# A change to a kernel

A Trainium2 kernel in raw Bass. Each change is traced through the code before it is run; then its result is given, and at the end why.

## The inputs

The reference program's inputs, by name, type and shape:

~~~text
x: float32 [4096, 128]
adj: float32 [4096, 4096]
L0_gnn_kernel: float32 [128, 128]
L0_gnn_bias: float32 [128]
L0_gnn_beta: float32 [4096]
L0_ffn_Wr: float32 [128, 64]
L0_ffn_br: float32 [64]
L0_ffn_W1: float32 [64, 128, 256]
L0_ffn_b1: float32 [64, 256]
L0_ffn_W2: float32 [64, 256, 128]
L0_ffn_b2: float32 [64, 128]
~~~

## The kernel

This version passes the check below. Parts that the changes do not touch are left out, as marked.

~~~python
from contextlib import ExitStack
import numpy as np
import concourse.bass as bass
from concourse import mybir
ALU = mybir.AluOpType
ACT = mybir.ActivationFunctionType
AX_X = mybir.AxisListType.X
F32 = mybir.dt.float32
F32R = mybir.dt.float32r
BF16 = mybir.dt.bfloat16
I32 = mybir.dt.int32
U32 = mybir.dt.uint32
P = 128
N = 4096
D = 128
H = 256
E = 64
K = 2
EPS = 1e-5
HC = H // P
TILES = N // P
GT = 4
NT = 2 * GT
GN = GT * P
TILES_OF = (4, 4, 4, 4, 4, 4, 4, 2, 1, 1)
GROUPS = len(TILES_OF)
FIRST_TILE = tuple(sum(TILES_OF[:g]) for g in range(GROUPS))
FULL = TILES_OF.index(2)
CJ = 4
CHUNKS = TILES // CJ
ROW = D + 4
ANSWER = D
PAD_DMAS = 8
PAD_RUN = 8
PAD_BLOCKS = P // PAD_RUN // PAD_DMAS
PADS = ((0, 0, 1, 0, 1, 0, 0, 1), (0, 1, 0, 1, 1, 1, 1, 0))
EXPERT_ROWS = N
NO_ANSWER = 1 << 20
SKIP = 1 << 21
B1_COL = H + HC * D
B2_COL = B1_COL + HC
WCOLS = B2_COL + 1
QUAD = 4
SLOTS = 8
SP_SLOTS = 4
BUFS, DEEP = 2, 4
LIST_BANK = 3
EARLY = 2 * SLOTS
REST_CAP = N * K // P + E
OCTETS = (EARLY + REST_CAP) // SLOTS
FIRST_SPLITS = (5, 6)
SPLITS = tuple((g, k) for g in range(GROUPS)
               for k in (FIRST_SPLITS if g == 0 else range(7) if g < FULL else range(3) if g == FULL else ()))
PARTS = 3
RING = 5
BATCHES = ((4, 4), (8, 4), (12, 8), (20, 8), (28, 4), (0, 4))
X_BEFORE = (1, 3, 4, 6)
OUT_CH = 4
OUT_STEPS = TILES // OUT_CH
def batch_of(j):
    return next(b for b, (first, count) in enumerate(BATCHES) if first <= j < first + count)
def half_made(b):
    return sum(count // 2 for _, count in BATCHES[:b])
def dve_half(b):
    first, count = BATCHES[b]
    return range(first, first + count // 2)
def act_half(b):
    first, count = BATCHES[b]
    return range(first + count // 2, first + count)
def z_made(j):
    b = batch_of(j)
    if j in dve_half(b):
        return "dve", half_made(b) + j - dve_half(b)[0] + 1
    return "act", half_made(b) + j - act_half(b)[0] + 1
def chunks_of(g):
    return CHUNKS * TILES_OF[g] // GT
def tiles_in_chunk(g):
    return TILES // chunks_of(g)
def chunk_order(g):
    own = FIRST_TILE[g] // tiles_in_chunk(g)
    return [k for k in range(chunks_of(g)) if k != own] + [own]
def chunk_no(g, k):
    return CHUNKS // GT * FIRST_TILE[g] + k
def group_and_chunk(n):
    g = next(g for g in range(GROUPS) if n < chunk_no(g, chunks_of(g)))
    return g, n - chunk_no(g, 0)
def is_split(g, k):
    return (g, k) in SPLITS
def split_no(g, k):
    return SPLITS.index((g, k))
def chunk_of_split(m):
    return chunk_no(*SPLITS[m])
def slot_of(g, k):
    return (chunk_no(g, k) + 1) % RING
def landed(g, k):
    return 16 * (chunk_no(g, k) // RING + 1)
def buffer_of(g):
    return FIRST_TILE[g] // GT % 2
def tiles_of(g):
    start = FIRST_TILE[g] % GT
    return range(start, start + TILES_OF[g])
def span_of(g):
    return slice(tiles_of(g)[0], tiles_of(g)[-1] + 1)
def columns_of(g):
    return slice(tiles_of(g)[0] * P, (tiles_of(g)[-1] + 1) * P)
def all_scattered(g):
    return sum(TILES_OF[h] for h in range(g + 1) if buffer_of(h) == buffer_of(g)) * K * 16
def lone_wait(eng, semaphore, value, passed):
    eng.wait_ge(semaphore, value)
    eng.sem_inc(passed, 1)
class Steps:
    def __init__(self, eng, sem):
        self.eng, self.sem, self.n = eng, sem, 0
    def after(self, instruction):
        instruction.then_inc(self.sem, 1)
        self.n += 1
        self.eng.wait_ge(self.sem, self.n)
def program(nc, x, adj_t, gnn_w, gnn_b, beta, wr, br, w_pack, out):
    rows = nc.dram_tensor("dispatched_rows", [E * EXPERT_ROWS, ROW], F32).ap()
    y_tok = nc.dram_tensor("expert_answers", [N * K, D], F32).ap()
    with ExitStack() as ctx:
        def sb(name, shape, dt=F32):
            return ctx.enter_context(nc.sbuf_tensor(name, shape, dt))
        def sem(name):
            return ctx.enter_context(nc.semaphore(name))
        def psum(name, cols):
            return ctx.enter_context(nc.psum_tensor(name, [P, cols], F32))
# ... lines 128 to 138 left out
        xt_ps = [rank_bank, spare_bank]
        up_ps = agg_ps
        down_ps = [pair[:, 0:512], pair[:, 512:1024], turn_ps[:], logit_bank[:]]
        last_ps = logit_bank
# ... lines 143 to 157 left out
        before = sb("before", [P, P], BF16)
# ... lines 159 to 208 left out
        table = sb("table", [2, P], I32)
        early_table = sb("early_table", [1, EARLY], I32)
        capped = sb("capped", [P, E])
        handled = sb("handled", [P, E])
# ... lines 213 to 218 left out
        def in_ring(cols, pattern, **sizes):
            nonlocal taken
            taken += cols
            assert taken <= RING * CJ * GN
            return ring[:, taken - cols:taken].rearrange(pattern, **sizes)
        w_sb = in_ring(SLOTS * WCOLS, "p (s c) -> p s c", s=SLOTS)
        xin = in_ring(SLOTS * ROW, "p (s c) -> p s c", s=SLOTS)
        xt_sb = sb("xt_sb", [P, 2, P])
        h_sb = in_ring(DEEP * HC * P, "p (b c t) -> p b c t", b=DEEP, c=HC)
        y_sb = in_ring(SLOTS * D, "p (s f) -> p s f", s=SLOTS)
        ans = sb("ans", [P, SLOTS], I32)
# ... lines 230 to 281 left out
        tile_in = [sem(f"tile_in{s}") for s in range(SLOTS)]
        x_turned = sem("x_turned")
        xt_ready = sem("xt_ready")
        up_done = sem("up_done")
        h_ready = sem("h_ready")
        down_done = sem("down_done")
        y_ready = sem("y_ready")
        y_out = [sem(f"y_out{s}") for s in range(SLOTS)]
        y_back = [sem(f"y_back{c}") for c in range(OUT_STEPS)]
        gates_done = sem("gates_done")
# ... lines 292 to 294 left out
        def quads_in_use(eng):
            return eng.value_load(table[1:2, 0:1], min_val=REST_CAP // 2 // QUAD, max_val=(EARLY + REST_CAP) // QUAD)
        def load_starts(engine, starts, first, tiles):
            return nc.values_load_multi_w_load_instructions(
                starts[0:1, bass.ds(first, tiles)], engines=[engine], min_val=0, max_val=E * EXPERT_ROWS - P)[1]
        def wait_full_scattered(eng):
            eng.wait_ge(scattered[buffer_of(FULL - 1)], all_scattered(FULL - 1))
            eng.wait_ge(scattered[buffer_of(FULL - 2)], all_scattered(FULL - 2))
        def wait_all_scattered(eng):
            eng.wait_ge(scattered[buffer_of(FULL - 1)], all_scattered(FULL - 1))
            eng.wait_ge(scattered[buffer_of(GROUPS - 1)], all_scattered(GROUPS - 1))
        def load_weights(eng, start, s):
            eng.dma_start(w_sb[:, s], w_pack[bass.ds(start // EXPERT_ROWS, 1)].rearrange("a p c -> (a p) c")).then_inc(tile_in[s], 16)
        def load_rows(eng, start, s):
            eng.dma_start(xin[:, s], rows[bass.ds(start, P), :]).then_inc(tile_in[s], 16)
        def load_tile(eng, start, s):
            load_weights(eng, start, s)
            load_rows(eng, start, s)
        def ahead(eng, turn, half, quads, steps):
            start, end = half * QUAD, half * QUAD + QUAD
            alike = end - max(distance for distance, _ in steps)
            def run(tiles, with_next):
                for s in tiles:
                    for distance, step in steps:
                        n = s + distance
                        if n < end or with_next:
                            if n < SLOTS:
                                step(turn, n)
                            else:
                                step(turn + 1, n - SLOTS)
            run(range(start, alike), False)
            with eng.If(turn * 2 + (half + 1) < quads):
                run(range(alike, end), True)
            with eng.If(turn * 2 + (half + 1) >= quads):
                run(range(alike, end), False)
        def ahead_once(turn, s, steps):
            for distance, step in steps:
                n = s + distance
                step(turn + n // SLOTS, n % SLOTS)
        def down_bank(turn, s):
            if isinstance(turn, int) and turn == 0 and s == LIST_BANK:
                return 0
            return s % DEEP
        SP, ACTIVATION = mybir.EngineType.SP, mybir.EngineType.Activation
        def group(g):
            return slice(FIRST_TILE[g], FIRST_TILE[g] + TILES_OF[g])
        block = ctx.enter_context(nc.Block())
        @block.sync
        def _(sp):
            x_tiles = x.rearrange("(p t) f -> p t f", p=P)
            def load_x(b):
                first, count = BATCHES[b]
                sp.dma_start(x_sb[:, first:first + count], x_tiles[:, first:first + count]).then_inc(x_in[b], 16)
            load_x(0)
            def load_chunk(g, k):
                before_n = chunk_no(g, k) - RING
                if before_n >= 0:
                    before_g, before_k = group_and_chunk(before_n)
                    if is_split(before_g, before_k):
                        sp.wait_ge(lo_ready, split_no(before_g, before_k) + 1)
                    else:
                        sp.wait_ge(chunk_used, before_n + 1)
                s = slot_of(g, k)
                sp.dma_start(adj_sb[:, s], adj_t[chunk_no(g, chunk_order(g)[k])]).then_inc(adj_in[s], 16)
            for k in range(CHUNKS):
                load_chunk(0, k)
                if k < len(X_BEFORE) - 1:
                    for b in range(X_BEFORE[k], X_BEFORE[k + 1]):
                        load_x(b)
                if k == 1:
                    sp.wait_ge(bias_zero, 1)
                    sp.dma_start(gnn_w_sb[:], gnn_w).then_inc(params_in, 16)
                    sp.dma_start(beta_sb[:], beta).then_inc(params_in, 16)
                    sp.dma_start(gnn_b_sb[P - 1:P, :], gnn_b.partition_broadcast(1)).then_inc(params_in, 16)
                    sp.dma_start(wr_sb[:], wr).then_inc(params_in, 16)
                    sp.dma_start(br_sb[:], br.partition_broadcast(P)).then_inc(params_in, 16)
            sp.wait_ge(consts, 1)
            blocks = rows.rearrange("(e s r) c -> e s (r c)", e=E, r=PAD_RUN)
            padded = 0
            for g in range(1, GROUPS):
                for k in range(chunks_of(g)):
                    load_chunk(g, k)
                    for _ in range(PADS[g - 1][k] if g <= len(PADS) else 0):
                        start = padded // PAD_BLOCKS % 2 * E
                        sp.dma_start(blocks[:, padded:padded + PAD_BLOCKS],
                                     pad_rows[start:start + E, None, :].to_broadcast([E, PAD_BLOCKS, PAD_RUN * ROW])).then_inc(prefilled, 16)
                        padded += PAD_BLOCKS
            assert padded == P // PAD_RUN
            def next_tile(start, turn, s):
                sp.wait_ge(down_done, turn * SLOTS + (s + 1 + DEEP))
                load_tile(sp, start, s)
            sp.wait_ge(early_table_ready, 1)
            starts = load_starts(SP, early_table, 0, SLOTS)
            sp.wait_ge(chunk_used, chunk_no(GROUPS - 1, 0))
            for s in range(SLOTS):
                load_weights(sp, starts[s], s)
            wait_full_scattered(sp)
            for s in range(SLOTS):
                load_rows(sp, starts[s], s)
            starts = load_starts(SP, early_table, SLOTS, SP_SLOTS)
            for s in range(SP_SLOTS):
                next_tile(starts[s], 0, s)
            sp.wait_ge(table_ready, 1)
            quads = quads_in_use(sp)
            wait_all_scattered(sp)
            with sp.Fori(1, OCTETS - 1) as turn:
                with sp.If(turn * 2 + 2 < quads):
                    starts = load_starts(SP, table, turn * SLOTS + (SLOTS - EARLY), SP_SLOTS)
                    for s in range(QUAD):
                        next_tile(starts[s], turn, s)
                    with sp.If(turn * 2 + 3 < quads):
                        for s in range(QUAD, SP_SLOTS):
                            next_tile(starts[s], turn, s)
            for s in range(SLOTS):
                sp.wait_ge(y_out[s], ((quads + (1 if s < QUAD else 0)) // 2) * 16)
            answers = y_tok.rearrange("(p t k) f -> p t k f", p=P, k=K)
            for c in range(OUT_STEPS):
                sp.dma_start(y_in[:, c * OUT_CH:(c + 1) * OUT_CH], answers[:, c * OUT_CH:(c + 1) * OUT_CH]).then_inc(y_back[c], 16)
            for c in range(OUT_STEPS):
                sp.wait_ge(o_ready, c + 1)
                sp.dma_start(out.rearrange("(p t) f -> p t f", p=P)[:, c * OUT_CH:(c + 1) * OUT_CH],
                             x_sb[:, c * OUT_CH:(c + 1) * OUT_CH]).then_inc(stored, 16)
            sp.wait_ge(stored, 16 * OUT_STEPS)
        @block.gpsimd
        def _(pool):
            own = Steps(pool, pool_own)
            pool.memset(eps_sb[:], EPS).then_inc(eps_ready, 1)
            pool.memset(ones_b[:], 1.0).then_inc(ones_ready, 1)
            pool.memset(z_sb[:, :, D - 1:D], 1.0).then_inc(z_ones, 1)
            pool.memset(gnn_b_sb[:], 0.0).then_inc(bias_zero, 1)
            pool.memset(ident[:], 0.0)
            pool.memset(last_row[:], 0.0)
            pool.memset(before[:], 0.0)
            pool.memset(ones_f[:], 1.0)
            pool.memset(seen[:], 0.0)
            own.after(pool.memset(payload[:, :, :, :, ANSWER + 1:ROW], 0.0))
            pool.affine_select(out=ident[:], in_=ident[:], compare_op=ALU.not_equal, fill=1.0, base=0,
                               pattern=[[-1, P]], channel_multiplier=1)
            pool.affine_select(out=last_row[:], in_=last_row[:], compare_op=ALU.not_equal, fill=1.0, base=1 - P,
                               pattern=[[0, P]], channel_multiplier=1)
            pool.affine_select(out=before[:], in_=before[:], compare_op=ALU.is_ge, fill=1.0, base=0,
                               pattern=[[-1, P]], channel_multiplier=1)
            pool.iota(iota_e[:], [[1, E]], base=0, channel_multiplier=0, allow_small_or_imprecise_dtypes=True)
            pool.iota(iota_back[:], [[0, 1]], base=-P, channel_multiplier=1, allow_small_or_imprecise_dtypes=True)
            pool.iota(iota_part[:], [[0, 1]], base=0, channel_multiplier=1, allow_small_or_imprecise_dtypes=True)
            pool.iota(answer_tab[:], [[K, TILES], [1, K]], base=0, channel_multiplier=TILES * K,
                      allow_small_or_imprecise_dtypes=True)
            own.after(pool.memset(pad_rows[:], 0.0))
            pool.memset(pad_rows[:].rearrange("p (r c) -> p r c", r=PAD_RUN)[:, :, ANSWER:ANSWER + 1], float(NO_ANSWER))
            own.after(pool.tensor_copy(gnn_wd[:, D:D + 1], last_row[:, 0:1]))
            pool.sem_inc(consts, 1)
            def low_z(b):
                first, count = BATCHES[b]
                pool.wait_ge(z_hi_ready, b + 1)
                for t in range(first, first + count, GT):
                    quad = slice(t, t + GT)
                    pool.tensor_tensor(z_lo[:, quad, :], z_sb[:, quad, :], z_hi[:, quad, :].bitcast(F32),
                                       ALU.subtract).then_inc(z_lo_ready, 1)
            for b in range(len(BATCHES)):
                low_z(b)
            def dispatch(g):
                b, span = buffer_of(g), span_of(g)
                if g <= FULL:
                    if g >= 2:
                        pool.wait_ge(scattered[b], all_scattered(g - 2))
                    whole = slice(g * GT, g * GT + GT)
                    own.after(pool.tensor_copy(payload[:, b, :, :, ANSWER], answer_tab[:, whole, :]))
                pool.wait_ge(mask_ready, g + 1)
                if TILES_OF[g] == GT:
                    own.after(pool.tensor_tensor(more[:], mask[:, b, 0:2, :], mask[:, b, 2:4, :], ALU.add))
                    own.after(pool.tensor_tensor(more[:, 0, :], more[:, 0, :], more[:, 1, :], ALU.add))
                elif TILES_OF[g] == 2:
                    own.after(pool.tensor_tensor(more[:, 0, :], mask[:, b, span.start, :], mask[:, b, span.start + 1, :], ALU.add))
                pool.wait_ge(rank_done, g + 1)
                if g == FULL:
                    pool.wait_ge(early_total_done, 1)
                added = more[:, 0, :] if TILES_OF[g] > 1 else mask[:, b, span.start, :]
                pool.tensor_tensor(seen[:], seen[:], added, ALU.add).then_inc(seen_ready, 1)
                pool.wait_ge(prefilled, 16 * PAD_DMAS)
# ... lines 474 to 481 left out
            def scatter_answers(turn, s):
                lone_wait(pool, y_ready, turn * SLOTS + (s + 1 + DEEP), passed)
                pool.indirect_dma_start(y_tok, bass.IndirectOffsetOnAxis(ap=ans[:, s:s + 1], axis=0),
                                        y_sb[:, s, :], None, bounds_check=N * K - 1,
                                        oob_is_err=False).then_inc(y_out[s], 16)
            for s in range(SLOTS):
                scatter_answers(0, s)
            pool.wait_ge(table_ready, 1)
            quads = quads_in_use(pool)
            with pool.Fori(1, OCTETS) as turn:
                for half in range(2):
                    with pool.If(turn * 2 + half < quads):
                        for s in range(half * QUAD, half * QUAD + QUAD):
                            scatter_answers(turn, s)
        @block.scalar
        def _(act):
# ... lines 498 to 500 left out
            def root_z(b):
                first, count = BATCHES[b]
                act.wait_ge(var0, b + 1)
                nc.scalar.activation(root0[:, first:first + count], mv0[:, first:first + count, 1], ACT.Sqrt,
                                     bias=eps_sb[:]).then_inc(std0, 1)
            def make_z(b):
                act.wait_ge(shift0, b + 1)
                for t in act_half(b):
                    nc.scalar.activation(z_sb[:, t, 0:D - 1], x_sb[:, t, 0:D - 1], ACT.Identity,
                                         bias=shift0_sb[:, t:t + 1], scale=rstd0[:, t:t + 1]).then_inc(z_by_act, 1)
            def high_z(b):
                first, count = BATCHES[b]
                act.wait_ge(z_by_act, half_made(b + 1))
                act.wait_ge(z_by_dve, half_made(b + 1))
                nc.scalar.copy(z_hi[:, first:first + count, :], z_sb[:, first:first + count, :]).then_inc(z_hi_ready, 1)
            root_z(0)
            for b in range(len(BATCHES)):
                make_z(b)
                if b + 1 < len(BATCHES):
                    root_z(b + 1)
                high_z(b)
            def round_chunk(g, k):
                if not is_split(g, k):
                    return
                act.wait_ge(adj_in[slot_of(g, k)], landed(g, k))
                m = split_no(g, k)
                if m >= PARTS:
                    act.wait_ge(chunk_used, chunk_of_split(m - PARTS) + 1)
                nc.scalar.copy(high[:, m % PARTS], adj_sb[:, slot_of(g, k)]).then_inc(hi_ready, 1)
            def copy_agg(g):
                act.wait_ge(chunk_used, chunk_no(g, chunks_of(g)))
                nc.scalar.copy(agg_sb[:, columns_of(g)], agg_ps[g % 2][:, 0:TILES_OF[g] * P]).then_inc(agg_copied, 1)
            def root(g):
                act.wait_ge(var1, g + 1)
                nc.scalar.activation(std[:, span_of(g)], mv[:, span_of(g), 1], ACT.Sqrt, bias=eps_sb[:]).then_inc(std1, 1)
            def normalise(g):
                act.wait_ge(shift_ready, g + 1)
                if 2 <= g <= FULL:
                    act.wait_ge(scattered[buffer_of(g)], all_scattered(g - 2))
                for n, t in enumerate(tiles_of(g), FIRST_TILE[g]):
                    last = nc.scalar.activation(payload[:, buffer_of(g), t, :, 0:D],
                                                x_sb[:, n:n + 1, :].to_broadcast([P, K, D]), ACT.Identity,
                                                bias=shift[:, t:t + 1], scale=rstd[:, t:t + 1])
                last.then_inc(z1_ready, 1)
            def copy_z1t(g):
                act.wait_ge(z1_turned, g + 1)
                nc.scalar.copy(z1t[:, columns_of(g)], turn_ps[:, columns_of(g)]).then_inc(z1t_ready, 1)
            for k in FIRST_SPLITS:
                round_chunk(0, k)
            for k in range(PARTS):
                round_chunk(1, k)
            for g in range(1, FULL + 1):
                copy_agg(g - 1)
                round_chunk(g, 3)
                root(g - 1)
                round_chunk(g, 4)
                normalise(g - 1)
                round_chunk(g, 5)
                copy_z1t(g - 1)
                round_chunk(g, 6)
                for k in range(PARTS):
                    if g < FULL:
                        round_chunk(g + 1, k)
            for g in range(FULL, GROUPS):
                if g == GROUPS - 2:
                    act.wait_ge(early_list_turned, 1)
                    nc.scalar.copy(early_table[:], early_ps[0:1, E:E + EARLY]).then_inc(early_table_ready, 1)
                copy_agg(g)
                root(g)
                normalise(g)
                copy_z1t(g)
            act.wait_ge(early_table_ready, 1)
            act.wait_ge(diff_ready, 1)
            nc.scalar.activation(ex[:], diff[:], ACT.Exp).then_inc(ex_ready, 1)
            act.sem_inc(y_ready, DEEP)
            def copy_y(turn, s):
                act.wait_ge(down_done, turn * SLOTS + (s + 1 + DEEP))
                nc.scalar.copy(y_sb[:, s, :], down_ps[down_bank(turn, s)][:, 0:D]).then_inc(y_ready, 1)
            starts = load_starts(ACTIVATION, early_table, SLOTS + SP_SLOTS, SLOTS - SP_SLOTS)
            for s in range(SLOTS):
                copy_y(0, s)
                if s >= SP_SLOTS:
                    load_tile(act, starts[s - SP_SLOTS], s)
            act.wait_ge(table_ready, 1)
            quads = quads_in_use(act)
            wait_all_scattered(act)
            def copy_octet(turn):
                for half in range(2):
                    with act.If(turn * 2 + half < quads):
                        for s in range(half * QUAD, half * QUAD + QUAD):
                            copy_y(turn, s)
            with act.Fori(1, OCTETS - 1) as turn:
                with act.If(turn * 2 + 3 < quads):
                    starts = load_starts(ACTIVATION, table, turn * SLOTS + (SLOTS + SP_SLOTS - EARLY), SLOTS - SP_SLOTS)
                    for s in range(SLOTS):
                        copy_y(turn, s)
                        if s >= SP_SLOTS:
                            load_tile(act, starts[s - SP_SLOTS], s)
                with act.If(turn * 2 + 3 >= quads):
                    copy_octet(turn)
            copy_octet(OCTETS - 1)
            act.wait_ge(gates_done, 1)
            for c in range(OUT_STEPS):
                act.wait_ge(y_back[c], 16)
                for t in range(c * OUT_CH, (c + 1) * OUT_CH):
                    last = nc.scalar.activation(y_in[:, t, 1, :], y_in[:, t, 1, :], ACT.Identity, scale=gates[:, t, 1:2])
                last.then_inc(scaled, 1)
        @block.vector
        def _(dve):
            own = Steps(dve, dve_own)
            v = nc.vector
            def spread_x(b):
                first, count = BATCHES[b]
                dve.wait_ge(x_in[b], 16)
                for t in range(count):
                    last = v.bn_stats(stats0[:, b % 2, t, :], x_sb[:, first + t, :])
                own.after(last)
                for t in range(count):
                    last = v.bn_aggr(mv0[:, first + t, :], stats0[:, b % 2, t, :])
                last.then_inc(var0, 1)
            def make_z(b):
                first, count = BATCHES[b]
                tiles = slice(first, first + count)
                dve.wait_ge(std0, b + 1)
                own.after(v.reciprocal(rstd0[:, tiles], root0[:, tiles]))
                v.scalar_tensor_tensor(out=shift0_sb[:, tiles], in0=mv0[:, tiles, 0], scalar=-1.0, in1=rstd0[:, tiles],
                                       op0=ALU.mult, op1=ALU.mult).then_inc(shift0, 1)
                for t in dve_half(b):
                    v.tensor_scalar(z_sb[:, t, 0:D - 1], x_sb[:, t, 0:D - 1], mv0[:, t, 0:1], rstd0[:, t:t + 1],
                                    ALU.subtract, ALU.mult).then_inc(z_by_dve, 1)
            spread_x(0)
            for b in range(len(BATCHES)):
                if b + 1 < len(BATCHES):
                    spread_x(b + 1)
                make_z(b)
            def low_part(g, k):
                if not is_split(g, k):
                    return
                m = split_no(g, k)
                dve.wait_ge(hi_ready, m + 1)
                v.tensor_tensor(low[:, m % PARTS], adj_sb[:, slot_of(g, k)], high[:, m % PARTS].bitcast(F32),
                                ALU.subtract).then_inc(lo_ready, 1)
            def residual(g):
                dve.wait_ge(gnn_done, g + 1)
                if TILES_OF[g] == GT:
                    own.after(v.reciprocal(scale[:], gnn_ps[:, :, :, D]))
                else:
                    half, some = tiles_of(g)[0] // 2, slice(tiles_of(g)[0] % 2, tiles_of(g)[-1] % 2 + 1)
                    own.after(v.reciprocal(scale[:, half, some], gnn_ps[:, half, some, D]))
                for n, t in enumerate(tiles_of(g), FIRST_TILE[g]):
                    last = v.scalar_tensor_tensor(out=x_sb[:, n, :], in0=gnn_ps[:, t // 2, t % 2, 0:D],
                                                  scalar=scale[:, t // 2, t % 2:t % 2 + 1], in1=x_sb[:, n, :],
                                                  op0=ALU.mult, op1=ALU.add)
                own.after(last)
                for n, t in enumerate(tiles_of(g), FIRST_TILE[g]):
                    last = v.bn_stats(stats[:, t, :], x_sb[:, n, :])
                own.after(last)
                for t in tiles_of(g):
                    last = v.bn_aggr(mv[:, t, :], stats[:, t, :])
                last.then_inc(var1, 1)
            def shifts(g):
                dve.wait_ge(std1, g + 1)
                span = span_of(g)
                own.after(v.reciprocal(rstd[:, span], std[:, span]))
                v.scalar_tensor_tensor(out=shift[:, span], in0=mv[:, span, 0], scalar=-1.0, in1=rstd[:, span],
                                       op0=ALU.mult, op1=ALU.mult).then_inc(shift_ready, 1)
            def add_diag(g):
                k = chunks_of(g) - 1
                dve.wait_ge(adj_in[slot_of(g, k)], landed(g, k))
                chunk = adj_sb[:, slot_of(g, k), :].rearrange("p (u n) -> p u n", u=tiles_in_chunk(g))
                for t in range(TILES_OF[g]):
                    own_rows = chunk[:, (FIRST_TILE[g] + t) % tiles_in_chunk(g), t * P:(t + 1) * P]
                    n = FIRST_TILE[g] + t
                    v.scalar_tensor_tensor(out=own_rows, in0=ident[:], scalar=beta_sb[:, n:n + 1], in1=own_rows,
                                           op0=ALU.mult, op1=ALU.add).then_inc(diag_added, 1)
# ... lines 676 to 690 left out
            def place(g):
                dve.wait_ge(rank_done, g + 1)
                span = span_of(g)
                for k in range(K):
                    last = v.tensor_tensor(work[:, span, k, :], hot[:, span, k, :], rank_ps[:, span], ALU.mult)
                own.after(last)
                own.after(v.tensor_reduce(rank[:, span], work[:, span], AX_X, ALU.add))
                v.scalar_tensor_tensor(out=slot[:, buffer_of(g), span], in0=top_i[:, span, 0:K], scalar=float(EXPERT_ROWS),
                                       in1=rank[:, span], op0=ALU.mult, op1=ALU.add).then_inc(slots_ready, 1)
# ... lines 700 to 737 left out
                choose(g - 1)
                if g < FULL:
                    low_part(g + 1, 0)
                place(g - 1)
                if g < FULL:
                    low_part(g + 1, 1)
                    low_part(g + 1, 2)
            residual(FULL)
            shifts(FULL)
            add_diag(FULL + 1)
            list_early()
            choose(FULL)
            for g in range(FULL + 1, GROUPS):
                residual(g)
                if g + 1 < GROUPS:
                    add_diag(g + 1)
                    place(g - 1)
                    shifts(g)
                else:
                    shifts(g)
                    place(g - 1)
                choose(g)
            place(GROUPS - 1)
            v.tensor_tensor(diff[:], top[:, :, 1], top[:, :, 0], ALU.subtract).then_inc(diff_ready, 1)
            def list_counts():
                dve.wait_ge(total_done, 1)
                v.tensor_scalar(spare[:], last_ps[:, 0:E], float(-P), 0.0, ALU.add, ALU.max)
                own.after(v.tensor_scalar(cnt_i[:], last_ps[:, 0:E], float(P - 1), None, ALU.add))
                own.after(v.tensor_scalar(tiles_i[:], cnt_i[:], 7, None, ALU.logical_shift_right))
                own.after(v.tensor_copy(tiles_f[:], tiles_i[:]))
                own.after(v.tensor_tensor(tiles_f[:], tiles_f[:], handled[:], ALU.subtract))
            total = upto[:, E - 1:E]
            def list_totals():
                own.after(v.tensor_tensor_scan(upto[:], tiles_f[:], ones_f[:, 0:E], 0.0, ALU.add, ALU.mult))
                v.tensor_scalar(past[:], upto[:], iota_part[:], None, ALU.is_le)
                v.scalar_tensor_tensor(out=lw[:], in0=upto[:], scalar=iota_part[:], in1=upto[:], op0=ALU.is_le, op1=ALU.mult)
                v.tensor_tensor(in_use, iota_part[:], total, ALU.is_lt)
                own.after(v.tensor_scalar(q_i[:, 0:1], total, float(EARLY + QUAD - 1), None, ALU.add))
                v.tensor_scalar(q_i[:, 1:2], q_i[:, 0:1], 2, None, ALU.logical_shift_right)
                own.after(v.tensor_reduce(expert, past[:], AX_X, ALU.add))
            def list_experts():
                v.tensor_reduce(first, lw[:], AX_X, ALU.max)
                v.scalar_tensor_tensor(out=own_handled[:], in0=iota_e[:], scalar=expert, in1=handled[:], op0=ALU.is_equal, op1=ALU.mult)
                own.after(v.scalar_tensor_tensor(out=own_spare[:], in0=iota_e[:], scalar=expert, in1=spare[:], op0=ALU.is_equal, op1=ALU.mult))
                v.tensor_reduce(latest, own_spare[:], AX_X, ALU.add)
                own.after(v.tensor_reduce(held, own_handled[:], AX_X, ALU.add))
            def list_starts():
                own.after(v.tensor_tensor(base, first, held, ALU.subtract))
                own.after(v.tensor_scalar(wanted, iota_part[:], base, float(P), ALU.subtract, ALU.mult))
                own.after(v.tensor_tensor(taken_row, wanted, latest, ALU.min))
                own.after(v.scalar_tensor_tensor(out=start_row, in0=expert, scalar=float(EXPERT_ROWS), in1=taken_row,
                                                 op0=ALU.mult, op1=ALU.add))
                v.tensor_tensor(lst[:, 0:1], start_row, in_use, ALU.mult)
                v.tensor_copy(lst[:, 1:2], q_i[:, 1:2])
                own.after(v.tensor_tensor(again, wanted, taken_row, ALU.subtract))
                own.after(v.tensor_scalar(again, again, float(-P), in_use, ALU.add, ALU.mult))
                own.after(v.tensor_scalar(again_diag[:], ident[:], again, None, ALU.mult))
                dve.sem_inc(list_ready, 1)
            def list_to_tables():
                dve.wait_ge(list_turned, 1)
                v.tensor_copy(table[:], last_ps[0:2, 0:P]).then_inc(table_ready, 1)
                v.tensor_scalar(skip_tab[:, EARLY:EARLY + P], last_ps[:, P:2 * P], iota_back[:], float(SKIP), ALU.is_gt, ALU.mult).then_inc(skip_ready, 1)
            def make_gates():
                dve.wait_ge(ex_ready, 1)
                own.after(v.tensor_scalar(den[:], ex[:], 1.0, None, ALU.add))
                own.after(v.reciprocal(den[:], den[:]))
                v.tensor_copy(gates[:, :, 0], den[:])
                own.after(v.tensor_tensor(gates[:, :, 1], ex[:], den[:], ALU.mult))
                dve.sem_inc(gates_done, 1)
            dve.sem_inc(xt_ready, BUFS)
            dve.sem_inc(h_ready, BUFS)
            def copy_xt(turn, s):
                dve.wait_ge(x_turned, turn * SLOTS + (s + 1 + BUFS))
                dve.wait_ge(up_done, turn * SLOTS + (s + 1))
                v.tensor_copy(xt_sb[:, s % 2, :], xt_ps[s % 2][:, 0:P]).then_inc(xt_ready, 1)
            def relu(turn, s):
                if not isinstance(turn, int) or turn > 0:
                    dve.wait_ge(y_out[s], turn * 16)
                v.tensor_tensor(ans[:, s:s + 1], xin[:, s, ANSWER:ANSWER + 1],
                                skip_tab[:, bass.ds(turn * SLOTS + s, 1)], ALU.add)
                dve.wait_ge(up_done, turn * SLOTS + (s + 1 + BUFS))
                dve.wait_ge(down_done, turn * SLOTS + (s + 1))
                for c in range(HC):
                    last = v.tensor_scalar(h_sb[:, s % DEEP, c, :], up_ps[s % 2][:, c * P:(c + 1) * P],
                                           w_sb[:, s, B1_COL + c:B1_COL + c + 1], 0.0, ALU.add, ALU.max)
                last.then_inc(h_ready, 1)
            steps = [(1, relu), (3, copy_xt)]
            copy_xt(0, 0)
            copy_xt(0, 1)
            relu(0, 0)
            copy_xt(0, 2)
            for s in range(SLOTS):
                ahead_once(0, s, steps)
                if s == 0:
                    list_counts()
                if s == 1:
                    list_totals()
                if s == 2:
                    list_experts()
                if s == 3:
                    list_starts()
                if s == 5:
                    list_to_tables()
                if s == 6:
                    make_gates()
            dve.wait_ge(skip_ready, 1)
            dve.wait_ge(table_ready, 1)
            quads = quads_in_use(dve)
            with dve.Fori(1, OCTETS) as turn:
                for half in range(2):
                    with dve.If(turn * 2 + half < quads):
                        ahead(dve, turn, half, quads, steps)
            for c in range(OUT_STEPS):
                tiles = range(c * OUT_CH, (c + 1) * OUT_CH)
                dve.wait_ge(y_back[c], 16)
                for t in tiles:
                    last = v.scalar_tensor_tensor(out=x_sb[:, t, :], in0=y_in[:, t, 0, :], scalar=gates[:, t, 0:1],
                                                  in1=x_sb[:, t, :], op0=ALU.mult, op1=ALU.add)
                own.after(last)
                dve.wait_ge(scaled, c + 1)
                xs = x_sb[:, tiles[0]:tiles[-1] + 1, :]
                v.tensor_tensor(xs, xs, y_in[:, tiles[0]:tiles[-1] + 1, 1, :], ALU.add).then_inc(o_ready, 1)
        @block.tensor
        def _(pe):
            mm = nc.tensor.matmul
            def warm(products, where):
                for _ in range(products):
                    mm(where[:, 0:512], ones_b[:], ones_b[:, None, :].to_broadcast([P, GT, P]), start=True, stop=True)
            pe.wait_ge(ones_ready, 1)
            warm(14, spare_bank)
            pe.wait_ge(z_ones, 1)
            def gnn(g):
                if g > 0:
                    pe.wait_ge(var1, g)
                pe.wait_ge(wd_ready, 1)
                pe.wait_ge(agg_copied, g + 1)
                for t in tiles_of(g):
                    last = mm(gnn_ps[:, t // 2, t % 2, :], agg_sb[:, t * P:(t + 1) * P], gnn_wd[:], start=True, stop=True)
                last.then_inc(gnn_done, 1)
            def turn_z1(g):
                pe.wait_ge(z1_ready, g + 1)
                for t in tiles_of(g):
                    last = nc.tensor.transpose(turn_ps[:, t * P:(t + 1) * P], payload[:, buffer_of(g), t, 0, 0:D], ident[:])
                last.then_inc(z1_turned, 1)
            def router(g):
                pe.wait_ge(z1t_ready, g + 1)
                for t in tiles_of(g):
                    last = mm(logit_ps[:, t, :], z1t[:, t * P:(t + 1) * P], wr_sb[:], start=True, stop=True)
                last.then_inc(logits_done, 1)
            def ranks(g):
                pe.wait_ge(mask_ready, g + 1)
                if g > 0:
                    pe.wait_ge(seen_ready, g)
                span, count = span_of(g), TILES_OF[g]
                own = mask[:, buffer_of(g), span]
                mm(rank_ps[:, span], before[:], own, start=True, stop=False)
                last = mm(rank_ps[:, span], ones_b[:], seen[:, None, :].to_broadcast([P, count, E]), start=False, stop=(count == 1))
                for t in range(1, count):
                    last = mm(rank_ps[:, span.start + t:span.stop, :], ones_b[:], own[:, t - 1:t, :].to_broadcast([P, count - t, E]),
                              start=False, stop=(t == count - 1))
                last.then_inc(rank_done, 1)
            def whole_chunk(g, k, step):
                pe.wait_ge(adj_in[slot_of(g, k)], landed(g, k))
                if k == chunks_of(g) - 1:
                    pe.wait_ge(diag_added, FIRST_TILE[g] + TILES_OF[g])
                count = tiles_in_chunk(g)
                chunk = adj_sb[:, slot_of(g, k), :].rearrange("p (u n) -> p u n", u=count)
                for u in range(count):
                    j = chunk_order(g)[k] * count + u
                    step(k * count + u, j)
                    last = mm(agg_ps[g % 2][:, 0:TILES_OF[g] * P], z_sb[:, j, :], chunk[:, u, :],
                              start=(k + u == 0), stop=(k + 1 == chunks_of(g) and u + 1 == count))
                last.then_inc(chunk_used, 1)
# ... lines 911 to 926 left out
            def no_step(_, j):
                pass
            def z_here(_, j):
                maker, made = z_made(j)
                pe.wait_ge(z_by_dve if maker == "dve" else z_by_act, made)
            for k in range(CHUNKS):
                if is_split(0, k):
                    pe.wait_ge(z_lo_ready, k + 1)
                    split_chunk(0, k, no_step)
                else:
                    whole_chunk(0, k, z_here)
                if k == CHUNKS // 2:
# ... lines 939 to 942 left out
            def total_early():
                pe.wait_ge(seen_ready, FULL)
                mm(early_ps[:, 0:E], ones_b[:], seen[:], start=True, stop=True).then_inc(early_total_done, 1)
            def turn_early_list():
                pe.wait_ge(early_list_ready, 1)
                nc.tensor.transpose(early_ps[0:2, E:E + P], early_lst[:], ident[:]).then_inc(early_list_turned, 1)
            def step_full(g, j):
                if j == 2:
                    gnn(g - 1)
                if j == 16:
                    turn_z1(g - 1)
                if j == 20:
                    router(g - 1)
                if j == 28:
                    ranks(g - 1)
            def step_half(j):
                if j == 2:
                    gnn(FULL - 1)
                if j == 20:
                    turn_z1(FULL - 1)
                if j == 23:
                    router(FULL - 1)
                if j == 30:
                    ranks(FULL - 1)
            def step_next(j):
                if j == 3:
                    gnn(FULL)
                if j == 5:
                    total_early()
                if j == 19:
                    turn_z1(FULL)
                if j == 22:
                    router(FULL)
                if j == 30:
                    turn_early_list()
            def step_last(j):
                if j == 2:
                    gnn(FULL + 1)
                if j == 5:
                    ranks(FULL)
                if j == 14:
                    turn_z1(FULL + 1)
                if j == 17:
                    router(FULL + 1)
                if j == 24:
                    ranks(FULL + 1)
            for g in range(1, GROUPS):
                def step(j, _):
                    if g < FULL:
                        step_full(g, j)
                    elif g == FULL:
                        step_half(j)
                    elif g == FULL + 1:
                        step_next(j)
                    else:
                        step_last(j)
                for k in range(chunks_of(g)):
                    (split_chunk if is_split(g, k) else whole_chunk)(g, k, step)
            gnn(GROUPS - 1)
            turn_z1(GROUPS - 1)
            router(GROUPS - 1)
            ranks(GROUPS - 1)
            pe.sem_inc(x_turned, BUFS)
            pe.sem_inc(up_done, BUFS)
            pe.sem_inc(down_done, DEEP)
            def turn_x(turn, s):
                pe.wait_ge(tile_in[s], turn * 32 + 32)
                pe.wait_ge(xt_ready, turn * SLOTS + (s + 1))
                nc.tensor.transpose(xt_ps[s % 2][:, 0:P], xin[:, s, 0:D], ident[:]).then_inc(x_turned, 1)
            def up(turn, s):
                pe.wait_ge(xt_ready, turn * SLOTS + (s + 1 + BUFS))
                pe.wait_ge(h_ready, turn * SLOTS + (s + 1))
                for c in range(HC):
                    last = mm(up_ps[s % 2][:, c * P:(c + 1) * P], w_sb[:, s, c * P:(c + 1) * P], xt_sb[:, s % 2, :],
                              start=True, stop=True)
                last.then_inc(up_done, 1)
            def down(turn, s):
                pe.wait_ge(y_ready, turn * SLOTS + (s + 1))
                if isinstance(turn, int) and turn == 0 and s == LIST_BANK:
                    pe.wait_ge(y_ready, DEEP + 1)
                if isinstance(turn, int) and turn == 0 and s == DEEP:
                    pe.wait_ge(y_ready, DEEP + s)
                y = down_ps[down_bank(turn, s)][:, 0:D]
                mm(y, w_sb[:, s, B2_COL:B2_COL + 1].to_broadcast([P, P]), ident[:], start=True, stop=False)
                pe.wait_ge(h_ready, turn * SLOTS + (s + 1 + BUFS))
                for c in range(HC):
                    last = mm(y, h_sb[:, s % DEEP, c, :], w_sb[:, s, H + c * D:H + (c + 1) * D],
                              start=False, stop=(c == HC - 1))
                last.then_inc(down_done, 1)
            turn_x(0, 0)
            turn_x(0, 1)
# ... lines 1034 to 1037 left out
            mm(last_ps[:, 0:E], ones_b[:], seen[:], start=True, stop=True).then_inc(total_done, 1)
            steps = [(3, turn_x), (0, down), (2, up)]
            for s in range(SLOTS):
                if s == SLOTS - 1:
                    pe.wait_ge(skip_ready, 1)
                ahead_once(0, s, steps)
                if s == 4:
                    pe.wait_ge(list_ready, 1)
# ... lines 1046 to 1049 left out
            with pe.Fori(1, OCTETS) as turn:
                for half in range(2):
                    with pe.If(turn * 2 + half < quads):
                        ahead(pe, turn, half, quads, steps)
def kernel(x, adj, L0_gnn_kernel, L0_gnn_bias, L0_gnn_beta, L0_ffn_Wr, L0_ffn_br, L0_ffn_W1, L0_ffn_b1, L0_ffn_W2, L0_ffn_b2):
    import concourse.bacc as bacc
# ... lines 1056 to 1062 left out
    w1 = a(L0_ffn_W1)
    w2 = a(L0_ffn_W2).reshape(E, HC, P, D).transpose(0, 2, 1, 3).reshape(E, P, HC * D)
    b1 = a(L0_ffn_b1).reshape(E, HC, P).transpose(0, 2, 1)
    b2 = a(L0_ffn_b2).reshape(E, P, 1)
    arrays = {
# ... lines 1068 to 1073 left out
    args = [nc.dram_tensor(name, v.shape, mybir.dt.from_np(v.dtype), kind="ExternalInput").ap() for name, v in arrays.items()]
    out = nc.dram_tensor("out", [N, D], F32, kind="ExternalOutput").ap()
# ... lines 1076 to 1079 left out
~~~

## The check

Each version is built for the chip and then run in the instruction-level simulator with its race detector on. The run must end, and the outputs must be finite and agree with the reference within bounds. A version can fail by a data race, a semaphore race, a deadlock, NaN or inf, wrong values, a read of memory that it has not written, or a refusal by the build. The simulator fills memory that was never written with NaN and refuses most reads of bytes that still belong to an earlier tile.

## Change 1, to the kernel above

~~~diff
--- before.py
+++ after.py
@@ -391,9 +391,10 @@
             wait_full_scattered(sp)
             for s in range(SLOTS):
                 load_rows(sp, starts[s], s)
-            starts = load_starts(SP, early_table, SLOTS, SP_SLOTS)
-            for s in range(SP_SLOTS):
-                next_tile(starts[s], 0, s)
+            for half in range(2):
+                starts = load_starts(SP, early_table, SLOTS + half * QUAD, QUAD)
+                for n in range(QUAD):
+                    next_tile(starts[n], 0, half * QUAD + n)
             sp.wait_ge(table_ready, 1)
             quads = quads_in_use(sp)
             wait_all_scattered(sp)
@@ -576,11 +577,18 @@
             def copy_y(turn, s):
                 act.wait_ge(down_done, turn * SLOTS + (s + 1 + DEEP))
                 nc.scalar.copy(y_sb[:, s, :], down_ps[down_bank(turn, s)][:, 0:D]).then_inc(y_ready, 1)
-            starts = load_starts(ACTIVATION, early_table, SLOTS + SP_SLOTS, SLOTS - SP_SLOTS)
+            def relu_by_act(s):
+                act.wait_ge(up_done, s + 1 + BUFS)
+                act.wait_ge(down_done, s + 1)
+                for c in range(HC):
+                    last = nc.scalar.activation(h_sb[:, s % DEEP, c, :], up_ps[s % 2][:, c * P:(c + 1) * P], ACT.Relu,
+                                                bias=w_sb[:, s, B1_COL + c:B1_COL + c + 1])
+                last.then_inc(h_ready, 1)
+            relu_by_act(0)
             for s in range(SLOTS):
+                if s + 1 < SLOTS:
+                    relu_by_act(s + 1)
                 copy_y(0, s)
-                if s >= SP_SLOTS:
-                    load_tile(act, starts[s - SP_SLOTS], s)
             act.wait_ge(table_ready, 1)
             quads = quads_in_use(act)
             wait_all_scattered(act)
@@ -810,24 +818,33 @@
                 dve.wait_ge(x_turned, turn * SLOTS + (s + 1 + BUFS))
                 dve.wait_ge(up_done, turn * SLOTS + (s + 1))
                 v.tensor_copy(xt_sb[:, s % 2, :], xt_ps[s % 2][:, 0:P]).then_inc(xt_ready, 1)
-            def relu(turn, s):
-                if not isinstance(turn, int) or turn > 0:
-                    dve.wait_ge(y_out[s], turn * 16)
+            def address(turn, s):
                 v.tensor_tensor(ans[:, s:s + 1], xin[:, s, ANSWER:ANSWER + 1],
                                 skip_tab[:, bass.ds(turn * SLOTS + s, 1)], ALU.add)
+            def relu(turn, s):
+                dve.wait_ge(y_out[s], turn * 16)
+                address(turn, s)
                 dve.wait_ge(up_done, turn * SLOTS + (s + 1 + BUFS))
                 dve.wait_ge(down_done, turn * SLOTS + (s + 1))
                 for c in range(HC):
                     last = v.tensor_scalar(h_sb[:, s % DEEP, c, :], up_ps[s % 2][:, c * P:(c + 1) * P],
                                            w_sb[:, s, B1_COL + c:B1_COL + c + 1], 0.0, ALU.add, ALU.max)
                 last.then_inc(h_ready, 1)
+            def address_and_copy_xt(s):
+                dve.wait_ge(x_turned, s + 1 + BUFS)
+                address(0, s)
+                copy_xt(0, s)
             steps = [(1, relu), (3, copy_xt)]
-            copy_xt(0, 0)
-            copy_xt(0, 1)
-            relu(0, 0)
-            copy_xt(0, 2)
+            address_and_copy_xt(0)
+            address_and_copy_xt(1)
+            address_and_copy_xt(2)
             for s in range(SLOTS):
-                ahead_once(0, s, steps)
+                if s + 3 < SLOTS:
+                    address_and_copy_xt(s + 3)
+                elif s + 1 < SLOTS:
+                    copy_xt(1, s + 3 - SLOTS)
+                else:
+                    ahead_once(0, s, steps)
                 if s == 0:
                     list_counts()
                 if s == 1:
~~~

### Trace

1. The diff, in order.
 - SP: turn 1's early tiles now cover all eight slots (two halves of four starts from `early_table`). Touches `w_sb`, `xin`, `tile_in[4..7]`, `down_done`.
 - ACT: `relu_by_act(s)` reads `up_ps[s % 2]` and `w_sb`, writes `h_sb[:, s % DEEP]`, and increments `h_ready`. It runs one slot ahead of `copy_y(0, s)`. ACT's early loads are removed.
 - DVE: `address` is split out of `relu`. Turn 0 uses `address_and_copy_xt`, and the first relu left on DVE is `relu(1, 0)`. Touches `ans`, `xin`, `skip_tab`, `x_turned`, `xt_ready`, `h_ready`.

2. SP indices. For half 0, `early_table` columns 8..11 go to slots 0..3; for half 1, columns 12..15 go to slots 4..7. `EARLY` is 16, so the slices fit. `next_tile` waits `down_done >= s + 5`, and PE seeds 4, so `down(0, s)` is complete; for s = 7 the value is 12. ACT formerly loaded slots 4..7 after `copy_y(0, s)`, which waits for the same value, so no guard was lost.

3. Do SP and ACT now mix increments on `tile_in[4..7]`? SP brings them to 32 and then 64. ACT's next load comes in turn 1 after `copy_y(1, s)`. That needs `down(1, s)`, which follows `turn_x(1, s)` and its wait for 64. The 64 is therefore complete before ACT adds more.

4. Does the new load overwrite `xin` before `address(0, s)` has read it? `address` precedes `copy_xt(0, s)` on DVE, a strict FIFO. `copy_xt` raises `xt_ready`, `up(0, s)` waits on it, ACT's relu waits on `up_done`, and `down(0, s)` waits on `h_ready`. The reload waits on `down_done`. The new `address` read itself follows `dve.wait_ge(x_turned, s + 1 + BUFS)`, and `turn_x` has already waited for `tile_in[s]`. The chain also places `ans` ahead of `copy_y` and hence of Pool's `y_ready` wait. The first sixteen `skip_tab` columns are written in lines not printed, so nothing is claimed about them.

5. Operands of `relu_by_act`. ScalarE may read PSUM and write SBUF, and the bias is a `[P, 1]` column, which the Trainium skill's ScalarE page allows as a per-partition pointer. The result is relu(up + b1), the same as add then max. `w_sb` is in place because `up_done` follows `tile_in`. On `h_sb`, `down_done >= s + 1` gives, at s = 4, value 5, so `down(0, 0)` has released `h_sb[0]`. In PSUM, `up(0, s + 2)` waits for `h_ready >= s + 3`, which is the relu of slot s, so ACT and PE do not share a bank at once.

6. Can the new ACT order deadlock? ACT runs relu 0, relu 1, copy 0, relu 2, copy 1, up to relu 7, copy 6, copy 7. PE trip s runs `turn_x(s+3)`, `down(s)`, `up(s+2)`.
 - `down(0, 3)` needs `y_ready >= 5`, which is copy 0; that needs relu 1 and `down(0, 0)`, both earlier.
 - `down(0, 4)` needs `y_ready >= 8`, which is copy 3, behind relu 4. Relu 4 needs `up(0, 4)` from PE trip 2 and `down_done >= 5`.
 - `up(0, 6)` needs `h_ready >= 7`, which is relu 4 again.
 - PE's `list_ready` wait at s == 4 needs DVE's `list_starts`, behind `copy_xt(0, 6)`. That copy needs `turn_x(0, 6)` from PE trip 3 and `up_done >= 7`, which is `up(0, 4)`.
 - DVE's `copy_xt(1, 0)` needs `turn_x(1, 0)` from trip 5, before PE's `skip_ready` wait.
 
 No cycle appears in the printed lines.

7. `h_ready` now has two incrementing engines. DVE seeds 2 with `dve.sem_inc(h_ready, BUFS)`. ACT's first increment needs `up_done >= 3`, so `up(0, 0)` has passed `h_ready >= 1`. Only the seed can meet that wait, so the opening handover is ordered.

8. What of the closing handover, from ACT's relu of (0, 7) to DVE's `relu(1, 0)`? The intended count after ACT's eight is 10, and DVE's would make it 11.
 - DVE's `relu(1, 0)` waits `y_out[0] >= 16`, `up_done >= 8 + 1 + 2 = 11` and `down_done >= 9`.
 - `up_done` 11 is the seed 2 plus nine ups, so `up(1, 0)`. Its own wait is `h_ready >= 9`: the seed plus relus 0..6. Relu 7 is not needed, because `up_ps[0]` was last used by slot 6.
 - `down_done` 9 is `down(0, 4)`.
 - `y_out[0]` at 16 is the scatter of slot 0, which needs only `copy_y(0, 0)`.

9. Could another line order relu 7 first? ACT issues it after copy 5 and before copy 6, so an ordering would need something that waits for relu 7 or copies 6 or 7.
 - DVE's earlier `copy_xt(1, 0)` and `copy_xt(1, 1)` wait for `up_done` 9 and 10 and `x_turned` 11 and 12. `up(0, 7)` needs `h_ready >= 8`, which is relu 5.
 - `make_gates` waits on `ex_ready`, raised before ACT's first relu.
 - PE issues `up(1, 0)` in trip s = 6, behind `down(0, 6)`, which needs `h_ready >= 9` and `y_ready >= 7` (copy 2).
 - `turn_x(1, 0)` and `turn_x(1, 1)` depend on SP loads gated by `down(0, 0)` and `down(0, 1)`.
 - The unseen lines 1046 to 1049 follow the s == 4 branch. If they sit in that branch they cannot wait for relu 7, since that needs `up(0, 7)`, issued in trip 5; if they come after the loop they are too late for trip 6.
 
 Nothing printed orders the two increments.

10. Consequence. In trip 7 PE runs `down(0, 7)`, with `pe.wait_ge(h_ready, turn * SLOTS + (s + 1 + BUFS))`, value 10. At count 9 either ACT's relu 7 or DVE's `relu(1, 0)` can supply the tenth increment. If DVE's is first, PE reads `h_sb[3]` while ACT has not written slot 7's values. `up(1, 1)` has the same threshold of 10 and could overwrite `up_ps[1]` under relu 7. In the old code both increments came from DVE, in queue order. The Trainium skill's architecture page says engines run in parallel and synchronize only through semaphores, so ACT and DVE have no implied order.

11. Later trips: `relu(1, 1)` needs `up(1, 1)`, behind `down(0, 7)` on PE. Apart from relu 7, DVE alone increments from there; the ambiguity begins at value 10.

12. Weighing. The loads, `address` move, operands and progress close. The open fault is that `h_ready >= 10` can be met by an increment from either of two unordered engines. ACT's relu 7 will probably come first in time, so the values may well be right, but the missing order holds on every schedule. The data race on `h_sb[3]` follows from it and ranks second. The forecast is a semaphore race reported on `h_ready`.

Verdict before the run: it fails with a semaphore race (chance of passing: 8 in 100).

### Result

The version failed with a semaphore race.

~~~text
SemaphoreRace: DVE (I-2634) increments semaphore 171:h_ready from 10 to 11 and is not ordered after PE (I-4175)'s wait for it >= 10, which can be met by Activation (I-1560) (incremented it to 10) and also by this update: on hardware the wait may pass after either.
~~~

## Trying a fix

Steps 8 to 10 found it: Activation's I-1560 is relu 7, raising `h_ready` to 10; DVE's I-2634 is `relu(1, 0)`, raising it to 11. Neither orders DVE behind PE's wait for 10. DVE must follow Activation's increment, so it waits for `BUFS + SLOTS` first.

~~~diff
--- before.py
+++ after.py
@@ -845,4 +845,5 @@
                     copy_xt(1, s + 3 - SLOTS)
                 else:
+                    dve.wait_ge(h_ready, BUFS + SLOTS)
                     ahead_once(0, s, steps)
                 if s == 0:
~~~

The seed of 2 and Activation's eight increments make 10 before DVE adds the eleventh, so DVE's update follows everything that PE's wait counted. Relu 7 needs `up(0, 7)` and `down(0, 5)`, both from PE trip 5, whose DVE inputs precede the new wait; no printed cycle arises. A later race hidden by the first report, or an assumption about unprinted writes of `skip_tab`, remains the main risk. Chance of passing: 88 in 100.

The patched version passed the check.

The run confirms that `dve.wait_ge(h_ready, BUFS + SLOTS)` removes the reported race and that the run ends; the patched version was not run on a chip. The patch cures the fault: before `relu(1, 0)`, count 10 requires all eight of ACT's increments. It gives up the overlap of `relu(1, 0)`, and of what DVE issues behind it, with slot 7's relu. The printed lines show no second place to mend.

## Why change 1 failed

The rule is that an increment which a wait did not count is safe when it is ordered after the wait, or after the increments that the wait counted; `relu(1, 0)`'s was ordered after neither. Before the change DVE's own queue ordered both increments. A chip could be harmed (not run): PE could read `h_sb[3]` before slot 7 is written, or overwrite `up_ps[1]` while ACT reads it.

The trace in hindsight. The forecast before the first run was right. Step 8 decided it by listing the three gates of `relu(1, 0)` and finding none behind slot 7's relu; step 9 closed the other routes, and step 10 named the deciding value. Recounted, these hold: `up_done` 11 = 2 + 9, `down_done` 9 = 4 + 5, `y_ready` 7 = 4 + 3.

Step 9 reasoned about unprinted lines 1046 to 1049; the message confirms that nothing there orders the pair. Step 4 left the early `skip_tab` columns open, and the patched version's run reports no fault there. Step 12's "will probably come first in time" was a guess, though the message does show ACT's increment reaching 10 first. No run reported the second fault, on `h_sb[3]`, and the patched version closes it with the same wait.

To carry over. When part of a counted semaphore's increments moves to another engine, check at each handover that the new engine's first increment is ordered after every wait that does not count it, or after the increments that such a wait counts; holding it until the old engine's last one has arrived is one way. Recount what each of its waits actually needs, because a double-buffered gate can lag one slot behind.
